# A change to a kernel

A Trainium2 kernel in raw Bass. Each change is traced through the code before it is run; then its result is given, and at the end why.

## The inputs

From the reference program:

~~~python
kernel_name = 'mk_adaln_d1_jaxref_r8_563a82'
_drawn_inputs = setup_inputs
def setup_inputs(seed: int=0):
    np.random.seed(seed)
    _w = jnp.asarray
    def _L0_attn_setup():
        import jax, jax.numpy as jnp
        import numpy as np
        D_HEAD = 64
        MASK_FILL = -1000000.0
        key = jax.random.key(seed)
        ks = jax.random.split(key, 5)
        batch, seq, d_model, n_heads, d_head = (4, 256, 128, 16, D_HEAD)
        bound_qkv = float(np.sqrt(6.0 / (d_model + n_heads * d_head)))
        bound_out = float(np.sqrt(6.0 / (d_head + n_heads * d_model)))
        return {'resid': jax.random.normal(ks[0], (batch, seq, d_model), dtype=jnp.float32), 'W_Q': jax.random.uniform(ks[1], (d_model, n_heads, d_head), jnp.float32, -bound_qkv, bound_qkv), 'W_K': jax.random.uniform(ks[2], (d_model, n_heads, d_head), jnp.float32, -bound_qkv, bound_qkv), 'W_V': jax.random.uniform(ks[3], (d_model, n_heads, d_head), jnp.float32, -bound_qkv, bound_qkv), 'W_out': jax.random.uniform(ks[4], (d_head, n_heads, d_model), jnp.float32, -bound_out, bound_out), 'b_out': jnp.zeros((d_model,), dtype=jnp.float32)}
    _L0_attn_in = _L0_attn_setup()
    def _L0_ffn_setup():
        import jax, jax.numpy as jnp
        import numpy as np
        from jax import lax
        D = 128
        H = 512
        E = 8
        TOPK = 2
        key = jax.random.key(seed)
        ks = jax.random.split(key, 7)
        s = 0.02
        return {'x': jax.random.normal(ks[0], (2, 256, D), dtype=jnp.float32), 'W1': jax.random.normal(ks[1], (E, D, H), dtype=jnp.float32) * s, 'b1': jnp.zeros((E, H), dtype=jnp.float32), 'W2': jax.random.normal(ks[2], (E, H, D), dtype=jnp.float32) * s, 'b2': jnp.zeros((E, D), dtype=jnp.float32), 'Wr': jax.random.normal(ks[3], (D, E), dtype=jnp.float32) * s, 'br': jnp.zeros((E,), dtype=jnp.float32)}
    _L0_ffn_in = _L0_ffn_setup()
    _L0_c = _w((lambda *s: np.random.randn(*s).astype(np.float32) * 0.05)(16, 128))
    _L0_wmod = _w((lambda *s: np.random.randn(*s).astype(np.float32) * 0.05)(128, 6 * 128) * 128 ** (-0.5))
    _d = {'L0_attn_resid': _L0_attn_in['resid'], 'L0_attn_W_Q': _L0_attn_in['W_Q'], 'L0_attn_W_K': _L0_attn_in['W_K'], 'L0_attn_W_V': _L0_attn_in['W_V'], 'L0_attn_W_out': _L0_attn_in['W_out'], 'L0_attn_b_out': _L0_attn_in['b_out'], 'L0_ffn_W1': _L0_ffn_in['W1'], 'L0_ffn_b1': _L0_ffn_in['b1'], 'L0_ffn_W2': _L0_ffn_in['W2'], 'L0_ffn_b2': _L0_ffn_in['b2'], 'L0_ffn_Wr': _L0_ffn_in['Wr'], 'L0_ffn_br': _L0_ffn_in['br'], 'L0_c': _L0_c, 'L0_wmod': _L0_wmod}
    _x0 = _d['L0_attn_resid']
    _d['L0_attn_resid'] = jax.random.normal(jax.random.fold_in(jax.random.key(seed), 1), (16, 512, 128), dtype=_x0.dtype)
    del _x0
    return _d
def setup_inputs(seed=0):
    import zlib
    import numpy as np
    out = dict(_drawn_inputs(seed))
    spreads = {'L0_attn_b_out': (0.0, 0.338),
     'L0_ffn_b1': (0.0, 0.8),
     'L0_ffn_b2': (0.0, 0.487),
     'L0_ffn_br': (0.0, 0.46)}
    factors = {'L0_attn_W_Q': 8.0,
     'L0_attn_W_K': 8.0,
     'L0_attn_W_V': 4.134,
     'L0_attn_W_out': 4.081,
     'L0_ffn_W1': 5.97,
     'L0_ffn_W2': 5.39,
     'L0_ffn_Wr': 3.655}
    for name, (base, spread) in spreads.items():
        noise = np.random.default_rng([zlib.crc32(name.encode()), seed]).standard_normal(out[name].shape)
        drawn = base * np.exp(spread * noise) if base else spread * noise
        out[name] = jnp.asarray(drawn.astype(out[name].dtype))
    for name, factor in factors.items():
        out[name] = (out[name] * factor).astype(out[name].dtype)
    return out
~~~

## The kernel

This version passes the check below. Parts that the changes do not touch are left out, as marked.

~~~python
from contextlib import ExitStack
import concourse.bass as bass
from concourse import mybir
F32 = mybir.dt.float32
F32R = mybir.dt.float32r
ALU = mybir.AluOpType
ACT = mybir.ActivationFunctionType
AX = mybir.AxisListType
ds = bass.ds
P = 128
EPS = 1e-5
NEG = -1e30
BIG = 3e38
GATE_MIN = 0.25
ROW_ORDER = [3, 2, 0, 1]
UNITS = [[3], [2, 0], [1]]
UNIT_END = [1, 3, 4]
ROW_AT = {3: 0, 2: 512, 0: 896, 1: 1024}
ROW_IN_BANK = {3: 0, 2: 0, 0: 384, 1: 0}
HEAD_COLS = 1280
V_CHUNKS = [[0, 1, 2], [3], [4], [5], [6], [7], [], []]
KEY_AT = {0: 0, 1: 512, 3: 896, 2: 1024}
def adaln_moe_kernel(nc, resid, W_Q, W_K, W_V, W_out, b_out, W1, b1, W2, b2, Wr, br, c_in, wmod, out):
    B, S, D = resid.shape
    NH, DH = W_Q.shape[1], W_Q.shape[2]
    E, _, H = W1.shape
    NT = S // P
    NP = NH // 2
    HC = H // P
    QK = NH * DH
    SCALE = float(DH) ** -0.5
    assert D == P and S == 512 and DH == 64 and NP == 8 and E == 8 and HC == 4 and B >= 3
    gates_dram = nc.dram_tensor("gates_dram", (B, 2 * D), F32, kind="Internal").ap()
    with ExitStack() as ctx:
        def sb(name, shape, dt=F32, at=ctx):
            return at.enter_context(nc.sbuf_tensor(name, shape, dt))
        def sem(name):
            return ctx.enter_context(nc.semaphore(name))
        banks = ctx.enter_context(nc.psum_tensor("banks", [P, 8, 512], F32))
        q_bank, k_bank = banks[:, 0, :], banks[:, 1, :]
        s_banks = [banks[:, 2 + i, :] for i in range(3)]
        t_banks = [banks[:, 5 + i, :] for i in range(2)]
        g_bank = banks[:, 7, :]
        x_all = sb("x_all", [P, B * NT, D])
        ident = sb("ident", [P, P])
        mod_cols = sb("mod_cols", [P, 6, B])
# ... lines 47 to 57 left out
        xn = sb("xn", [P, NT, D])
        hf = sb("hf", [P, S])
        def pair(per, b, p):
            return per * NP * b + per * p
        def wait_alone(engine, semaphore, count):
            engine.wait_ge(semaphore, count)
            engine.nop(nofuse=True)
        def batches(engine, body):
            body(0, True, False)
            with engine.Fori(1, B - 1) as b:
                body(b, False, False)
            body(B - 1, False, True)
        def before(b, p):
            return (b, p - 1) if p > 0 else (b - 1, NP - 1)
        def two_before(b, p):
            return before(*before(b, p))
        def after(b, p):
            return (b, p + 1) if p < NP - 1 else (b + 1, 0)
        x_in = sem("x_in")
        with ExitStack() as pa:
# ... lines 78 to 179 left out
                    def _(act):
                        act.wait_ge(cols_ok, 2)
                        act.activation(e_c, c_cols, ACT.Exp, scale=-1.0).then_inc(exp_c, 1)
# ... lines 183 to 214 left out
            z_ps = sem("z_ps")
            v_ps = sem("v_ps")
            lnT_ps = sem("lnT_ps")
            o_ps = sem("o_ps")
            q_hi = sem("q_hi")
            k_hi = sem("k_hi")
            t_act = sem("t_act")
            p_exp = sem("p_exp")
            v_done = sem("v_done")
            h_full = sem("h_full")
            q_lo = sem("q_lo")
            k_lo = sem("k_lo")
# ... lines 227 to 229 left out
            z_done = sem("z_done")
# ... lines 231 to 235 left out
            o_biased = sem("o_biased")
# ... lines 237 to 242 left out
            with nc.Block() as block:
                @block.sync
                def _(sp):
                    def dup(b, p):
                        for h in range(2):
                            src, dst = (0, DH) if h == 0 else (DH, 0)
                            sp.wait_ge(k_hi, pair(2, b, p) + h + 1)
                            sp.dma_start(k_hi2[dst:dst + DH, p % 2, h, :].bitcast(F32),
                                         k_hi2[src:src + DH, p % 2, h, :].bitcast(F32)).then_inc(k_dup[p % 2], 16)
                    def body(b, first, last):
                        if first:
                            dup(0, 0)
                        for p in range(NP):
                            if p == 0 and not last:
                                sp.wait_ge(x_in, 16 * b + 16)
                                sp.dma_start(x_all[:, ds((b + 1) * NT, NT), :],
                                             resid[ds(b + 1, 1)].rearrange("b (t p) d -> p (b t) d", p=P))\
                                    .then_inc(x_in, 16)
                            if not (last and p == NP - 1):
                                dup(*after(b, p))
                    batches(sp, body)
                @block.gpsimd
                def _(pool):
                    def inv_std(b):
                        wait_alone(pool, ln_mv, NT * b + NT)
                        pool.tensor_scalar(var_eps[:, :], meanvar[:, :, 1], EPS, 1.0, ALU.add, ALU.mult)\
                            .then_inc(ln_eps, 1)
                        pool.wait_ge(ln_eps, b + 1)
                        pool.tensor_tensor(rstd[:, :], var_eps[:, :], neg_half[:, :], ALU.pow).then_inc(ln_rstd, 1)
                    inv_std(0)
                    def body(b, first, last):
                        for p in range(NP):
                            if p == 4 and not last:
                                inv_std(b + 1)
                            for h in range(2):
                                wait_alone(pool, rden, pair(2, b, p) + h + 1)
                                for r in ROW_ORDER:
                                    at, n = ROW_AT[r], (r + 1) * P
                                    part = probs[:, p % 2, h, at:at + n]
                                    pool.tensor_scalar(part, part, rdenom[:, p % 2, 4 * h + r:4 * h + r + 1], 1.0,
                                                       ALU.mult, ALU.mult)\
                                        .then_inc(p_norm, 1)
                    batches(pool, body)
                @block.tensor
                def _(pe):
                    def split_product(ps, a, b):
                        pe.matmul(ps, a[0], b[0], start=True, stop=False)
                        pe.matmul(ps, a[1], b[0], start=False, stop=False)
                        return pe.matmul(ps, a[0], b[1], start=False, stop=True)
                    h_cols = (h_hi[:, :], h_lo[:, :])
                    def project(b, p, v_chunks):
                        pe.wait_ge(h_rest, b + 1)
                        if v_chunks is not None:
                            pe.wait_ge(v_done, v_chunks)
                        for w, bank, read in ((wq, q_bank, q_lo), (wk, k_bank, k_lo)):
                            if not isinstance(b, int) or b > 0 or p > 0:
                                pe.wait_ge(read, pair(2, b, p))
                            cols = slice(p * P, (p + 1) * P)
                            split_product(bank, (w[0][:, cols], w[1][:, cols]), h_cols).then_inc(qk_ps, 1)
                    def h_transposes(b):
                        pe.wait_ge(ln_xn, NT * b + NT)
                        for t in range(NT):
                            mm = pe.transpose(g_bank[:, t * P:(t + 1) * P], xn[:, t, :], ident[:, :])
                        mm.then_inc(lnT_ps, 1)
                    def scores(b, p, h, u, begin):
                        if h == 0 and u == 0:
                            pe.wait_ge(q_lo, pair(2, b, p) + 2)
                            pe.wait_ge(k_lo, pair(2, b, p) + 2)
                            pe.wait_ge(k_dup[p % 2], 128 * b + 32 * (p // 2) + 32)
                        if h == 1 or not begin:
                            pe.wait_ge(s_masked, pair(8, b, p) + 4 * (h - 1) + UNIT_END[u])
                        for r in UNITS[u]:
                            n = (r + 1) * P
                            at = ROW_IN_BANK[r]
                            ps = s_banks[u][:, at:at + n]
                            q = q_split[:, p % 2, h, r * P:(r + 1) * P]
                            pe.matmul(ps, q, k_hi2[:, p % 2, h, 0:n], start=True, stop=False)
                            mm = pe.matmul(ps, q, k_rest[:, p % 2, h, 0:n], start=False, stop=True)
                        mm.then_inc(s_ps, 1)
                    T_UNITS = [[(0, 0, r, r * P) for r in range(4)],
# ... lines 323 to 326 left out
                    def transposes(b, p, u, begin):
                        if u == 0:
                            pe.wait_ge(p_norm, pair(8, b, p) + 4)
                        if u == 2:
                            pe.wait_ge(p_norm, pair(8, b, p) + 8)
                        if u == 0 and not begin:
                            pe.wait_ge(t_act, pair(2, b, p))
                        if u == 1 and not begin:
                            pe.wait_ge(t_dve, pair(3, b, p))
                        if u == 2:
                            pe.wait_ge(t_dve, pair(3, b, p) + 1)
                        if u == 3:
                            pe.wait_ge(t_act, pair(2, b, p) + 1)
                        if u == 4:
                            pe.wait_ge(t_dve, pair(3, b, p) + 2)
                        bank = t_banks[(5 * p + u) % 2]
                        for h, c, r, at in T_UNITS[u]:
                            src = ROW_AT[r] + c * P
                            mm = pe.transpose(bank[:, at:at + P], probs[:, p % 2, h, src:src + P], ident[:, :])
                        mm.then_inc(t_ps, 1)
                    def weigh_values(b, p, g_free):
                        pe.wait_ge(t_dve, pair(3, b, p) + 3)
                        pe.wait_ge(t_act, pair(2, b, p) + 2)
                        pe.wait_ge(v_done, 8 * b + 4 + 4 * (p // 4))
                        pe.wait_ge(*g_free)
                        for c in range(NT):
                            for h in range(2):
                                n = S - c * P
                                hc = (2 * p + h) * DH
                                mm = pe.matmul(g_bank[h * DH:(h + 1) * DH, c * P:S], v_sb[:, c, hc:hc + DH],
                                               probs_T[:, h, KEY_AT[c]:KEY_AT[c] + n], start=(c == 0), stop=(c == NT - 1))
                        mm.then_inc(z_ps, 1)
                    def values(b, i):
                        t, half = i % 4, i // 4
                        if i > 0:
                            pe.wait_ge(v_done, 8 * b + i - 1)
                        toks, cols = slice(t * P, (t + 1) * P), slice(half * 512, half * 512 + 512)
                        split_product((q_bank, k_bank)[i % 2], (h_hi[:, toks], h_lo[:, toks]),
                                      (wv[0][:, cols], wv[1][:, cols])).then_inc(v_ps, 1)
                    def project_out(b):
                        pe.wait_ge(z_done, pair(1, b, NP))
                        for t in range(NT):
                            for p in range(NP):
                                mm = pe.matmul(g_bank[:, t * P:(t + 1) * P], z_T[:, p, t * P:(t + 1) * P], wo[:, p, :],
                                               start=(p == 0), stop=(p == NP - 1))
                        mm.then_inc(o_ps, 1)
                    def body(b, first, last):
                        if first:
                            h_transposes(0)
                            project(0, 0, None)
                        for p in range(NP):
                            begin = first and p == 0
                            prev, prev2 = before(b, p), two_before(b, p)
                            scores(b, p, 0, 0, begin)
                            if not (first and p < 2):
                                if first and p == 2:
                                    g_free = (h_full, 1)
                                elif p == 7 and not last:
                                    g_free = (h_full, b + 2)
                                elif p == 2:
                                    g_free = (o_biased, b)
                                else:
                                    g_free = (z_done, pair(1, *prev2))
                                weigh_values(*prev2, g_free)
                            scores(b, p, 0, 1, begin)
                            if not begin:
                                transposes(*prev, 0, first and p == 1)
                            scores(b, p, 0, 2, begin)
                            if not begin:
                                transposes(*prev, 1, first and p == 1)
                            if not (last and p == NP - 1):
                                project(*after(b, p), 8 * b + V_CHUNKS[p - 1][-1] + 1 if p > 0 and V_CHUNKS[p - 1] else None)
                            if p == 6 and not last:
                                pe.wait_ge(z_done, pair(1, b, p) - 1)
                                h_transposes(b + 1)
                            for u in range(3):
                                if not begin:
                                    transposes(*prev, 2 + u, False)
                                scores(b, p, 1, u, begin)
                            for i in V_CHUNKS[p]:
                                pe.wait_ge(q_lo, pair(2, b, p) + 4)
                                pe.wait_ge(k_lo, pair(2, b, p) + 4)
                                values(b, i)
                            if p == 1 and not first:
                                project_out(b - 1)
                    batches(pe, body)
                    end = B - 1
                    weigh_values(end, NP - 2, (z_done, pair(1, end, NP - 2)))
                    for u in range(5):
                        transposes(end, NP - 1, u, False)
                    weigh_values(end, NP - 1, (z_done, pair(1, end, NP - 1)))
                    project_out(end)
                @block.scalar
                def _(act):
                    def h_evac(b):
                        act.wait_ge(lnT_ps, b + 1)
                        if not isinstance(b, int) or b > 0:
                            act.wait_ge(h_rest, b)
                        act.activation(hf[:, :], g_bank, ACT.Identity, bias=mod_cols[:, 0, ds(b, 1)],
                                       scale=mod_cols[:, 1, ds(b, 1)]).then_inc(h_full, 1)
                    def round_qk(b, p, reused):
                        for n, (dst, bank, done) in enumerate(((q_split, q_bank, q_hi), (k_hi2, k_bank, k_hi))):
                            act.wait_ge(qk_ps, pair(2, b, p) + n + 1)
                            if reused and n == 0:
                                act.wait_ge(s_ps, pair(6, b, p) - 6)
                            for h in range(2):
                                half = slice(h * DH, (h + 1) * DH)
                                act.activation(dst[half, p % 2, h, :], bank[half, :], ACT.Copy).then_inc(done, 1)
                    def evac_T(b, p, u, begin):
                        act.wait_ge(t_ps, pair(5, b, p) + u + 1)
                        if not begin:
                            act.wait_ge(z_ps, pair(1, b, p))
                        act.activation(probs_T[:, u // 2, 512:1024], t_banks[(5 * p + u) % 2], ACT.Copy)\
                            .then_inc(t_act, 1)
                    def exponentials(b, p, h, rows):
                        for r in rows:
                            i = 4 * h + ROW_ORDER.index(r)
                            at, n, col = ROW_AT[r], (r + 1) * P, 4 * h + r
                            act.wait_ge(s_masked, pair(8, b, p) + i + 1)
                            part = probs[:, p % 2, h, at:at + n]
                            act.activation(part, part, ACT.Exp, bias=neg_max[:, p % 2, col:col + 1], scale=-1.0,
                                           accum_out=denom[:, p % 2, col:col + 1]).then_inc(p_exp, 1)
                    h_evac(0)
                    round_qk(0, 0, False)
                    def body(b, first, last):
                        for p in range(NP):
                            begin = first and p == 0
                            prev = before(b, p)
                            exponentials(b, p, 0, [3, 2, 0])
                            if not begin:
                                evac_T(*prev, 1, first and p == 1)
                            exponentials(b, p, 0, [1])
                            if not (last and p == NP - 1):
                                round_qk(*after(b, p), not begin)
                            if p == 6 and not last:
                                h_evac(b + 1)
                            if not begin:
                                evac_T(*prev, 3, False)
                            exponentials(b, p, 1, [3, 2, 0, 1])
                            for i in V_CHUNKS[p]:
                                act.wait_ge(v_ps, 8 * b + i + 1)
                                act.activation(v_sb[:, i % 4, (i // 4) * 512:(i // 4) * 512 + 512],
                                               (q_bank, k_bank)[i % 2], ACT.Copy).then_inc(v_done, 1)
                    batches(act, body)
                    evac_T(B - 1, NP - 1, 1, False)
                    evac_T(B - 1, NP - 1, 3, False)
                @block.vector
                def _(dve):
                    def ln_stats(b):
                        dve.wait_ge(x_in, 16 * b + 16)
                        for t in range(NT):
                            dve.bn_stats(stats[:, t, :], x_all[:, ds(b * NT + t, 1), :].rearrange("p a d -> p (a d)"))\
                                .then_inc(ln_stat, 1)
                        for t in range(NT):
                            wait_alone(dve, ln_stat, NT * b + t + 1)
                            dve.bn_aggr(meanvar[:, t, :], stats[:, t, :]).then_inc(ln_mv, 1)
                    def ln_apply(b):
                        dve.wait_ge(ln_rstd, b + 1)
                        if not isinstance(b, int) or b > 0:
                            dve.wait_ge(lnT_ps, b)
                        for t in range(NT):
                            dve.tensor_scalar(xn[:, t, :], x_all[:, ds(b * NT + t, 1), :].rearrange("p a d -> p (a d)"),
                                              meanvar[:, t, 0:1], rstd[:, t:t + 1], ALU.subtract, ALU.mult)\
                                .then_inc(ln_xn, 1)
                    def split_h(b):
                        dve.wait_ge(h_full, b + 1)
                        if not isinstance(b, int) or b > 0:
                            dve.wait_ge(qk_ps, pair(2, b, 0))
                        dve.tensor_copy(h_hi[:, :], hf[:, :]).then_inc(h_rounded, 1)
                        dve.wait_ge(h_rounded, b + 1)
                        dve.tensor_tensor(h_lo[:, :], hf[:, :], h_hi[:, :].bitcast(F32), ALU.subtract).then_inc(h_rest, 1)
                    def rest_qk(b, p):
                        for h in range(2):
                            own, other = slice(h * DH, (h + 1) * DH), slice((1 - h) * DH, (2 - h) * DH)
                            dve.wait_ge(q_hi, pair(2, b, p) + h + 1)
                            dve.tensor_tensor(q_split[other, p % 2, h, :], q_bank[own, :],
                                              q_split[own, p % 2, h, :].bitcast(F32), ALU.subtract).then_inc(q_lo, 1)
                        for h in range(2):
                            own = slice(h * DH, (h + 1) * DH)
                            dve.wait_ge(k_hi, pair(2, b, p) + h + 1)
                            dve.tensor_tensor(k_rest[own, p % 2, h, :], k_bank[own, :],
                                              k_hi2[own, p % 2, h, :].bitcast(F32), ALU.subtract).then_inc(k_lo, 1)
                    def evac_T(b, p, u, begin):
                        dve.wait_ge(t_ps, pair(5, b, p) + u + 1)
                        if not begin:
                            dve.wait_ge(z_ps, pair(1, b, p))
                        bank = t_banks[(5 * p + u) % 2]
                        if u < 4:
                            dst, src = probs_T[:, u // 2, 0:512], bank
                        else:
                            dst, src = probs_T[:, :, 1024:1280], bank.rearrange("p (h n) -> p h n", h=2)
                        dve.tensor_copy(dst, src).then_inc(t_dve, 1)
                    def mask_and_max(b, p, h, u, early):
                        if h == 0 and u == 0 and not early:
                            wait_alone(dve, t_ps, pair(5, b, p) - 5)
                        wait_alone(dve, s_ps, pair(6, b, p) + 3 * h + u + 1)
                        for r in UNITS[u]:
                            at, n, col = ROW_AT[r], (r + 1) * P, ROW_IN_BANK[r]
                            dve.tensor_tensor_reduce(out=probs[:, p % 2, h, at:at + n], in0=s_banks[u][:, col:col + n],
                                                     in1=mask_w[:, 512 - n:512], scale=-SCALE, scalar=BIG,
                                                     op0=ALU.add, op1=ALU.min,
                                                     accum_out=neg_max[:, p % 2, 4 * h + r:4 * h + r + 1])\
                                .then_inc(s_masked, 1)
                    def invert_sums(b, p, h):
                        dve.wait_ge(p_exp, pair(8, b, p) + 4 * h + 4)
                        dve.reciprocal(rdenom[:, p % 2, 4 * h:4 * h + 4], denom[:, p % 2, 4 * h:4 * h + 4])\
                            .then_inc(rden, 1)
                    def evac_z(b, p):
                        dve.wait_ge(z_ps, pair(1, b, p) + 1)
                        dve.tensor_copy(z_T[:, p, :], g_bank).then_inc(z_done, 1)
                    def add_bias(b):
                        dve.wait_ge(o_ps, b + 1)
                        dve.tensor_tensor(attn[:, :, :], g_bank.rearrange("p (t d) -> p t d", t=NT),
                                          bo_b[:, :].unsqueeze(1).broadcast_to([P, NT, D]), ALU.add).then_inc(o_biased, 1)
                    def add_attention(b):
                        dve.wait_ge(o_biased, b + 1)
                        dve.tensor_tensor(attn[:, :, :], attn[:, :, :],
                                          gate_a[:, ds(b, 1), :].broadcast_to([P, NT, D]), ALU.mult).then_inc(o_gated, 1)
                        dve.wait_ge(o_gated, b + 1)
                        xs = x_all[:, ds(b * NT, NT), :]
                        dve.tensor_tensor(xs, xs, attn[:, :, :], ALU.add).then_inc(x_mid, 1)
                    ln_stats(0)
                    ln_apply(0)
                    split_h(0)
                    rest_qk(0, 0)
                    def body(b, first, last):
                        for p in range(NP):
                            begin = first and p == 0
                            early = first and p < 2
                            prev, prev2 = before(b, p), two_before(b, p)
                            if p == 2 and not first:
                                add_bias(b - 1)
                            mask_and_max(b, p, 0, 0, early)
                            if not begin:
                                invert_sums(*prev, 1)
                            if not early:
                                evac_z(*prev2)
                            mask_and_max(b, p, 0, 1, early)
                            if not begin:
                                evac_T(*prev, 0, first and p == 1)
                            mask_and_max(b, p, 0, 2, early)
                            if not (last and p == NP - 1):
                                rest_qk(*after(b, p))
                            invert_sums(b, p, 0)
                            if p == 6 and not last:
                                split_h(b + 1)
                            if not begin:
                                evac_T(*prev, 2, False)
                            mask_and_max(b, p, 1, 0, early)
                            mask_and_max(b, p, 1, 1, early)
                            if not begin:
                                evac_T(*prev, 4, False)
                            mask_and_max(b, p, 1, 2, early)
                            if p == 2 and not first:
                                add_attention(b - 1)
                            if p == 3 and not last:
                                ln_stats(b + 1)
                            if p == 5 and not last:
                                ln_apply(b + 1)
                    batches(dve, body)
                    end = B - 1
                    invert_sums(end, NP - 1, 1)
                    evac_z(end, NP - 2)
                    for u in (0, 2, 4):
                        evac_T(end, NP - 1, u, False)
# ... lines 592 to 594 left out
        with ExitStack() as pb:
# ... lines 596 to 624 left out
            with nc.Block() as block:
                @block.sync
                def _(sp):
                    sp.dma_start(w1_raw, W1.rearrange("e d h -> d e h")).then_inc(load_w1, 16)
                    sp.dma_start(w2_sb[:, :, :, :], W2.rearrange("e (c p) d -> p e c d", p=P)).then_inc(load_w2, 16)
                    sp.wait_ge(load_w2, 16)
                @block.vector
                def _(dve):
                    CHAIN = 7 + NT
# ... lines 634 to 684 left out
                def _(pool):
                    with pool.Fori(0, B) as b:
                        wait_alone(pool, r_mv, NT * b + NT)
                        pool.tensor_scalar(var_eps[:, :], meanvar[:, :, 1], EPS, 1.0, ALU.add, ALU.mult).then_inc(r_eps, 1)
                        pool.wait_ge(r_eps, b + 1)
                        pool.tensor_tensor(rstd[:, :], var_eps[:, :], neg_half[:, :], ALU.pow).then_inc(r_rstd, 1)
                @block.scalar
                def _(act):
                    with act.Fori(0, B) as b:
                        act.wait_ge(r_T_ps, b + 1)
                        act.activation(hf[:, :], banks[:, 0, :], ACT.Identity, bias=mod_cols[:, 3, ds(b, 1)],
                                       scale=mod_cols[:, 4, ds(b, 1)]).then_inc(r_full, 1)
                        act.wait_ge(r_shift, b + 1)
                        act.activation(expd[:, :, :], shifted[:, :, :], ACT.Exp).then_inc(r_exp, 1)
# ... lines 699 to 744 left out
                    def body(b, first, last):
                        for e in range(E):
                            first_layer(b, e, first and e == 0)
                            if e > 0:
                                second_layer(b, e - 1, first and e < 3)
                        second_layer(b, E - 1, False)
                    batches(pe, body)
                @block.scalar
                def _(act):
                    def body(b, first, last):
                        for e in range(E):
                            if not (first and e < 2):
                                act.wait_ge(y_ps, E * b + e - 1)
                            for c in range(HC):
                                act.wait_ge(hid_ps, HC * (E * b + e) + c + 1)
                                act.activation(hidden[:, e % 2, c, :], banks[:, c, :], ACT.Gelu,
                                               bias=b1_cols[:, e * HC + c:e * HC + c + 1]).then_inc(hid, 1)
                    batches(act, body)
                @block.vector
                def _(dve):
                    def body(b, first, last):
                        if not first:
                            dve.wait_ge(y_out, b)
                        for e in range(E):
                            dve.wait_ge(y_ps, E * b + e + 1)
                            for t in range(NT):
                                y = banks[:, 4 + e % 2, t * P:(t + 1) * P]
                                w = wts[:, ds(b * NT + t, 1), e:e + 1].rearrange("p a e -> p (a e)")
                                if e == 0:
                                    dve.tensor_scalar(acc[:, t, :], y, w, None, ALU.mult).then_inc(y_acc, 1)
                                else:
                                    dve.wait_ge(y_acc, NT * (E * b + e - 1) + t + 1)
                                    dve.scalar_tensor_tensor(out=acc[:, t, :], in0=y, scalar=w, in1=acc[:, t, :],
                                                             op0=ALU.mult, op1=ALU.add).then_inc(y_acc, 1)
                        dve.wait_ge(y_acc, NT * E * b + NT * E)
                        dve.tensor_tensor(acc[:, :, :], acc[:, :, :],
                                          gate_b[:, ds(b, 1), :].broadcast_to([P, NT, D]), ALU.mult).then_inc(y_gated, 1)
                        dve.wait_ge(y_gated, b + 1)
                        if not first:
                            dve.wait_ge(stored, 16 * b)
                        dve.tensor_tensor(y_result[:, :, :], acc[:, :, :], x_all[:, ds(b * NT, NT), :], ALU.add)\
                            .then_inc(y_out, 1)
                    batches(dve, body)
                @block.sync
                def _(sp):
                    def body(b, first, last):
                        sp.wait_ge(y_out, b + 1)
                        sp.dma_start(out[ds(b, 1)].rearrange("b (t p) d -> p (b t) d", p=P), y_result[:, :, :])\
                            .then_inc(stored, 16)
                    batches(sp, body)
                    sp.wait_ge(stored, 16 * B)
_INS = ["L0_attn_resid", "L0_attn_W_Q", "L0_attn_W_K", "L0_attn_W_V", "L0_attn_W_out", "L0_attn_b_out",
        "L0_ffn_W1", "L0_ffn_b1", "L0_ffn_W2", "L0_ffn_b2", "L0_ffn_Wr", "L0_ffn_br", "L0_c", "L0_wmod"]
def kernel(**inputs):
# ... lines 799 to 804 left out
    for name in _INS:
        a = _np.ascontiguousarray(inputs[name])
        arrays[f"in_{name}_dram"] = a
        args.append(nc.dram_tensor(f"in_{name}_dram", a.shape, _mybir.dt.from_np(a.dtype), kind="ExternalInput").ap())
    shape = inputs["L0_attn_resid"].shape
    args.append(nc.dram_tensor("out_0_dram", shape, _mybir.dt.from_np(_np.dtype("float32")), kind="ExternalOutput").ap())
# ... lines 811 to 814 left out
~~~

## The check

Each version is built for the chip and then run in the instruction-level simulator with its race detector on. The run must end, and the outputs must be finite and agree with the reference within bounds. A version can fail by a data race, a semaphore race, a deadlock, NaN or inf, wrong values, a read of memory that it has not written, or a refusal by the build. The simulator fills memory that was never written with NaN and refuses most reads of bytes that still belong to an earlier tile.

## Change 1, to the kernel above

~~~diff
--- before.py
+++ after.py
@@ -18,7 +18,7 @@
 ROW_AT = {3: 0, 2: 512, 0: 896, 1: 1024}
 ROW_IN_BANK = {3: 0, 2: 0, 0: 384, 1: 0}
 HEAD_COLS = 1280
-V_CHUNKS = [[0, 1, 2], [3], [4], [5], [6], [7], [], []]
+V_CHUNKS = [[0, 1], [2, 3], [4], [5], [6], [7], [], []]
 KEY_AT = {0: 0, 1: 512, 3: 896, 2: 1024}
 def adaln_moe_kernel(nc, resid, W_Q, W_K, W_V, W_out, b_out, W1, b1, W2, b2, Wr, br, c_in, wmod, out):
     B, S, D = resid.shape
@@ -71,6 +71,8 @@
             return (b, p - 1) if p > 0 else (b - 1, NP - 1)
         def two_before(b, p):
             return before(*before(b, p))
+        def three_before(b, p):
+            return before(*two_before(b, p))
         def after(b, p):
             return (b, p + 1) if p < NP - 1 else (b + 1, 0)
         x_in = sem("x_in")
@@ -272,7 +274,7 @@
                     inv_std(0)
                     def body(b, first, last):
                         for p in range(NP):
-                            if p == 4 and not last:
+                            if p == 5 and not last:
                                 inv_std(b + 1)
                             for h in range(2):
                                 wait_alone(pool, rden, pair(2, b, p) + h + 1)
@@ -290,10 +292,10 @@
                         pe.matmul(ps, a[1], b[0], start=False, stop=False)
                         return pe.matmul(ps, a[0], b[1], start=False, stop=True)
                     h_cols = (h_hi[:, :], h_lo[:, :])
-                    def project(b, p, v_chunks):
+                    def project(b, p, banks_free):
                         pe.wait_ge(h_rest, b + 1)
-                        if v_chunks is not None:
-                            pe.wait_ge(v_done, v_chunks)
+                        if banks_free is not None:
+                            pe.wait_ge(*banks_free)
                         for w, bank, read in ((wq, q_bank, q_lo), (wk, k_bank, k_lo)):
                             if not isinstance(b, int) or b > 0 or p > 0:
                                 pe.wait_ge(read, pair(2, b, p))
@@ -302,7 +304,7 @@
                     def h_transposes(b):
                         pe.wait_ge(ln_xn, NT * b + NT)
                         for t in range(NT):
-                            mm = pe.transpose(g_bank[:, t * P:(t + 1) * P], xn[:, t, :], ident[:, :])
+                            mm = pe.transpose(q_bank[:, t * P:(t + 1) * P], xn[:, t, :], ident[:, :])
                         mm.then_inc(lnT_ps, 1)
                     def scores(b, p, h, u, begin):
                         if h == 0 and u == 0:
@@ -344,11 +346,12 @@
                             src = ROW_AT[r] + c * P
                             mm = pe.transpose(bank[:, at:at + P], probs[:, p % 2, h, src:src + P], ident[:, :])
                         mm.then_inc(t_ps, 1)
-                    def weigh_values(b, p, g_free):
+                    def weigh_values(b, p):
                         pe.wait_ge(t_dve, pair(3, b, p) + 3)
                         pe.wait_ge(t_act, pair(2, b, p) + 2)
                         pe.wait_ge(v_done, 8 * b + 4 + 4 * (p // 4))
-                        pe.wait_ge(*g_free)
+                        if not isinstance(b, int) or b > 0 or p > 0:
+                            pe.wait_ge(z_done, pair(1, b, p))
                         for c in range(NT):
                             for h in range(2):
                                 n = S - c * P
@@ -356,20 +359,23 @@
                                 mm = pe.matmul(g_bank[h * DH:(h + 1) * DH, c * P:S], v_sb[:, c, hc:hc + DH],
                                                probs_T[:, h, KEY_AT[c]:KEY_AT[c] + n], start=(c == 0), stop=(c == NT - 1))
                         mm.then_inc(z_ps, 1)
-                    def values(b, i):
+                    def values(b, p, i):
                         t, half = i % 4, i // 4
+                        pe.wait_ge((q_lo, k_lo)[i % 2], pair(2, b, p) + 4)
                         if i > 0:
                             pe.wait_ge(v_done, 8 * b + i - 1)
                         toks, cols = slice(t * P, (t + 1) * P), slice(half * 512, half * 512 + 512)
                         split_product((q_bank, k_bank)[i % 2], (h_hi[:, toks], h_lo[:, toks]),
                                       (wv[0][:, cols], wv[1][:, cols])).then_inc(v_ps, 1)
-                    def project_out(b):
-                        pe.wait_ge(z_done, pair(1, b, NP))
-                        for t in range(NT):
-                            for p in range(NP):
-                                mm = pe.matmul(g_bank[:, t * P:(t + 1) * P], z_T[:, p, t * P:(t + 1) * P], wo[:, p, :],
-                                               start=(p == 0), stop=(p == NP - 1))
-                        mm.then_inc(o_ps, 1)
+                    def project_out(b, t):
+                        if t == 0:
+                            pe.wait_ge(z_done, pair(1, b, NP))
+                            pe.wait_ge(k_lo, pair(2, b, NP) + 8 if b is not end else pair(2, b, NP))
+                        for p in range(NP):
+                            mm = pe.matmul(k_bank[:, t * P:(t + 1) * P], z_T[:, p, t * P:(t + 1) * P], wo[:, p, :],
+                                           start=(p == 0), stop=(p == NP - 1))
+                        if t == NT - 1:
+                            mm.then_inc(o_ps, 1)
                     def body(b, first, last):
                         if first:
                             h_transposes(0)
@@ -378,51 +384,57 @@
                             begin = first and p == 0
                             prev, prev2 = before(b, p), two_before(b, p)
                             scores(b, p, 0, 0, begin)
+                            if not (last and p == NP - 1):
+                                if p > 0 and V_CHUNKS[p - 1]:
+                                    banks_free = (v_done, 8 * b + V_CHUNKS[p - 1][-1] + 1)
+                                else:
+                                    banks_free = None
+                                if p == 3 and not first:
+                                    pe.wait_ge(o_biased, b)
+                                project(*after(b, p), banks_free)
+                            scores(b, p, 0, 1, begin)
+                            scores(b, p, 0, 2, begin)
                             if not (first and p < 2):
-                                if first and p == 2:
-                                    g_free = (h_full, 1)
-                                elif p == 7 and not last:
-                                    g_free = (h_full, b + 2)
-                                elif p == 2:
-                                    g_free = (o_biased, b)
-                                else:
-                                    g_free = (z_done, pair(1, *prev2))
-                                weigh_values(*prev2, g_free)
-                            scores(b, p, 0, 1, begin)
+                                weigh_values(*prev2)
+                            out_tiles = list(range(NT)) if p == 2 and not first else []
                             if not begin:
                                 transposes(*prev, 0, first and p == 1)
-                            scores(b, p, 0, 2, begin)
-                            if not begin:
                                 transposes(*prev, 1, first and p == 1)
-                            if not (last and p == NP - 1):
-                                project(*after(b, p), 8 * b + V_CHUNKS[p - 1][-1] + 1 if p > 0 and V_CHUNKS[p - 1] else None)
+                            scores(b, p, 1, 0, begin)
+                            if not begin:
+                                transposes(*prev, 2, False)
+                            for i in V_CHUNKS[p]:
+                                values(b, p, i)
                             if p == 6 and not last:
-                                pe.wait_ge(z_done, pair(1, b, p) - 1)
+                                pe.wait_ge(q_lo, pair(2, b, p) + 4)
                                 h_transposes(b + 1)
-                            for u in range(3):
-                                if not begin:
-                                    transposes(*prev, 2 + u, False)
-                                scores(b, p, 1, u, begin)
-                            for i in V_CHUNKS[p]:
-                                pe.wait_ge(q_lo, pair(2, b, p) + 4)
-                                pe.wait_ge(k_lo, pair(2, b, p) + 4)
-                                values(b, i)
-                            if p == 1 and not first:
-                                project_out(b - 1)
+                            if out_tiles:
+                                project_out(b - 1, out_tiles.pop(0))
+                            scores(b, p, 1, 1, begin)
+                            if not begin:
+                                transposes(*prev, 3, False)
+                            if out_tiles:
+                                project_out(b - 1, out_tiles.pop(0))
+                            scores(b, p, 1, 2, begin)
+                            if not begin:
+                                transposes(*prev, 4, False)
+                            for t in out_tiles:
+                                project_out(b - 1, t)
+                    end = B - 1
                     batches(pe, body)
-                    end = B - 1
-                    weigh_values(end, NP - 2, (z_done, pair(1, end, NP - 2)))
+                    weigh_values(end, NP - 2)
                     for u in range(5):
                         transposes(end, NP - 1, u, False)
-                    weigh_values(end, NP - 1, (z_done, pair(1, end, NP - 1)))
-                    project_out(end)
+                    weigh_values(end, NP - 1)
+                    for t in range(NT):
+                        project_out(end, t)
                 @block.scalar
                 def _(act):
                     def h_evac(b):
                         act.wait_ge(lnT_ps, b + 1)
                         if not isinstance(b, int) or b > 0:
                             act.wait_ge(h_rest, b)
-                        act.activation(hf[:, :], g_bank, ACT.Identity, bias=mod_cols[:, 0, ds(b, 1)],
+                        act.activation(hf[:, :], q_bank, ACT.Identity, bias=mod_cols[:, 0, ds(b, 1)],
                                        scale=mod_cols[:, 1, ds(b, 1)]).then_inc(h_full, 1)
                     def round_qk(b, p, reused):
                         for n, (dst, bank, done) in enumerate(((q_split, q_bank, q_hi), (k_hi2, k_bank, k_hi))):
@@ -452,21 +464,22 @@
                         for p in range(NP):
                             begin = first and p == 0
                             prev = before(b, p)
-                            exponentials(b, p, 0, [3, 2, 0])
-                            if not begin:
-                                evac_T(*prev, 1, first and p == 1)
-                            exponentials(b, p, 0, [1])
                             if not (last and p == NP - 1):
                                 round_qk(*after(b, p), not begin)
-                            if p == 6 and not last:
-                                h_evac(b + 1)
-                            if not begin:
-                                evac_T(*prev, 3, False)
-                            exponentials(b, p, 1, [3, 2, 0, 1])
+                            exponentials(b, p, 0, ROW_ORDER)
+                            if not begin:
+                                evac_T(*prev, 1, first and p == 1)
+                            exponentials(b, p, 1, [3])
                             for i in V_CHUNKS[p]:
                                 act.wait_ge(v_ps, 8 * b + i + 1)
                                 act.activation(v_sb[:, i % 4, (i // 4) * 512:(i // 4) * 512 + 512],
                                                (q_bank, k_bank)[i % 2], ACT.Copy).then_inc(v_done, 1)
+                            if p == 6 and not last:
+                                h_evac(b + 1)
+                            exponentials(b, p, 1, [2, 0])
+                            if not begin:
+                                evac_T(*prev, 3, False)
+                            exponentials(b, p, 1, [1])
                     batches(act, body)
                     evac_T(B - 1, NP - 1, 1, False)
                     evac_T(B - 1, NP - 1, 3, False)
@@ -495,17 +508,16 @@
                         dve.tensor_copy(h_hi[:, :], hf[:, :]).then_inc(h_rounded, 1)
                         dve.wait_ge(h_rounded, b + 1)
                         dve.tensor_tensor(h_lo[:, :], hf[:, :], h_hi[:, :].bitcast(F32), ALU.subtract).then_inc(h_rest, 1)
-                    def rest_qk(b, p):
-                        for h in range(2):
-                            own, other = slice(h * DH, (h + 1) * DH), slice((1 - h) * DH, (2 - h) * DH)
-                            dve.wait_ge(q_hi, pair(2, b, p) + h + 1)
-                            dve.tensor_tensor(q_split[other, p % 2, h, :], q_bank[own, :],
-                                              q_split[own, p % 2, h, :].bitcast(F32), ALU.subtract).then_inc(q_lo, 1)
-                        for h in range(2):
-                            own = slice(h * DH, (h + 1) * DH)
-                            dve.wait_ge(k_hi, pair(2, b, p) + h + 1)
-                            dve.tensor_tensor(k_rest[own, p % 2, h, :], k_bank[own, :],
-                                              k_hi2[own, p % 2, h, :].bitcast(F32), ALU.subtract).then_inc(k_lo, 1)
+                    def rest_q(b, p, h):
+                        own, other = slice(h * DH, (h + 1) * DH), slice((1 - h) * DH, (2 - h) * DH)
+                        dve.wait_ge(q_hi, pair(2, b, p) + h + 1)
+                        dve.tensor_tensor(q_split[other, p % 2, h, :], q_bank[own, :],
+                                          q_split[own, p % 2, h, :].bitcast(F32), ALU.subtract).then_inc(q_lo, 1)
+                    def rest_k(b, p, h):
+                        own = slice(h * DH, (h + 1) * DH)
+                        dve.wait_ge(k_hi, pair(2, b, p) + h + 1)
+                        dve.tensor_tensor(k_rest[own, p % 2, h, :], k_bank[own, :],
+                                          k_hi2[own, p % 2, h, :].bitcast(F32), ALU.subtract).then_inc(k_lo, 1)
                     def evac_T(b, p, u, begin):
                         dve.wait_ge(t_ps, pair(5, b, p) + u + 1)
                         if not begin:
@@ -536,7 +548,7 @@
                         dve.tensor_copy(z_T[:, p, :], g_bank).then_inc(z_done, 1)
                     def add_bias(b):
                         dve.wait_ge(o_ps, b + 1)
-                        dve.tensor_tensor(attn[:, :, :], g_bank.rearrange("p (t d) -> p t d", t=NT),
+                        dve.tensor_tensor(attn[:, :, :], k_bank.rearrange("p (t d) -> p t d", t=NT),
                                           bo_b[:, :].unsqueeze(1).broadcast_to([P, NT, D]), ALU.add).then_inc(o_biased, 1)
                     def add_attention(b):
                         dve.wait_ge(o_biased, b + 1)
@@ -548,43 +560,54 @@
                     ln_stats(0)
                     ln_apply(0)
                     split_h(0)
-                    rest_qk(0, 0)
+                    for h in range(2):
+                        rest_q(0, 0, h)
+                    for h in range(2):
+                        rest_k(0, 0, h)
                     def body(b, first, last):
                         for p in range(NP):
                             begin = first and p == 0
                             early = first and p < 2
-                            prev, prev2 = before(b, p), two_before(b, p)
-                            if p == 2 and not first:
+                            prev = before(b, p)
+                            has_next = not (last and p == NP - 1)
+                            if not (first and p < 3):
+                                evac_z(*three_before(b, p))
+                            if not begin:
+                                invert_sums(*prev, 1)
+                            if p == 3 and not first:
                                 add_bias(b - 1)
                             mask_and_max(b, p, 0, 0, early)
-                            if not begin:
-                                invert_sums(*prev, 1)
-                            if not early:
-                                evac_z(*prev2)
+                            if has_next:
+                                rest_q(*after(b, p), 0)
                             mask_and_max(b, p, 0, 1, early)
+                            if has_next:
+                                rest_q(*after(b, p), 1)
+                            mask_and_max(b, p, 0, 2, early)
+                            if has_next:
+                                rest_k(*after(b, p), 0)
                             if not begin:
                                 evac_T(*prev, 0, first and p == 1)
-                            mask_and_max(b, p, 0, 2, early)
-                            if not (last and p == NP - 1):
-                                rest_qk(*after(b, p))
+                            if has_next:
+                                rest_k(*after(b, p), 1)
+                            mask_and_max(b, p, 1, 0, early)
                             invert_sums(b, p, 0)
+                            if not begin:
+                                evac_T(*prev, 2, False)
                             if p == 6 and not last:
                                 split_h(b + 1)
-                            if not begin:
-                                evac_T(*prev, 2, False)
-                            mask_and_max(b, p, 1, 0, early)
                             mask_and_max(b, p, 1, 1, early)
+                            mask_and_max(b, p, 1, 2, early)
                             if not begin:
                                 evac_T(*prev, 4, False)
-                            mask_and_max(b, p, 1, 2, early)
-                            if p == 2 and not first:
+                            if p == 3 and not first:
                                 add_attention(b - 1)
-                            if p == 3 and not last:
+                            if p == 4 and not last:
                                 ln_stats(b + 1)
                             if p == 5 and not last:
                                 ln_apply(b + 1)
                     batches(dve, body)
                     end = B - 1
+                    evac_z(end, NP - 3)
                     invert_sums(end, NP - 1, 1)
                     evac_z(end, NP - 2)
                     for u in (0, 2, 4):
~~~

### Trace

1. The diff in order.
- `V_CHUNKS`: value chunk 2 moves from p=0 to p=1.
- `three_before`: index arithmetic only.
- Pool: `inv_std(b + 1)` moves from p=4 to p=5 (`ln_mv`, `ln_rstd`).
- `project`: takes a (semaphore, count) pair for `q_bank` and `k_bank`.
- `h_transposes`, `h_evac`: move from `g_bank` to `q_bank`.
- `weigh_values`: always waits on `z_done`.
- `values`: waits on one of `q_lo`, `k_lo`.
- `project_out`: one tile per call, into `k_bank`.
- PE body: `project` early, `project_out` spread over p=2, `o_biased` wait at p=3.
- ACT body: `round_qk` first, value copies and `h_evac` moved.
- DVE: `rest_qk` split in four; `add_bias` reads `k_bank`; `evac_z` runs three pairs behind; `add_bias` and `add_attention` at p=3; `ln_stats` at p=4; tail gains `evac_z(end, NP - 3)`.

2. Value chunks. At p=0, `values(b,0,0)` uses bank q after `q_lo` ≥ 16b+4, and `values(b,0,1)` uses bank k after `k_lo` ≥ 16b+4; both mean pair (b,1) has been read out. At p=1, i=2 waits `v_done` ≥ 8b+1 and i=3 waits 8b+2, so each bank's earlier chunk has been copied. `project(b,3)` at p=2 waits `v_done` ≥ 8b+4, and `weigh_values(b,0)` at p=2 waits 8b+4 too. Chunk 4 at p=2 overwrites half 1 of `v_sb`. Its last reader, `weigh_values(b-1,7)`, is issued at p=1, and matmuls complete in program order, so `v_ps` covers it. Closed.

3. Layer norm. DVE runs `ln_stats(b+1)` at the end of p=4, Pool runs `inv_std(b+1)` at p=5 and DVE runs `ln_apply(b+1)` at the end of p=5. Pool reaches p=5 after the normalisation of (b,4,1), whose `rden` DVE gives at the start of its p=5. No cycle. `h_transposes(b+1)` at p=6 waits `ln_xn` and `q_lo` ≥ 16b+16, which is pair (b,7) read out of `q_bank`. The next writer, `project(b+1,0)` at p=7, waits `h_rest` ≥ b+2, which follows `h_full`. `split_h(b+1)` waits `qk_ps` ≥ 16b+16, after all chunks that read `h_hi`. Closed.

4. Does the early `round_qk` overwrite live halves? For (b,p+1) it waits `s_ps` ≥ 6(8b+p+1)-6 = 6(8b+p), all scores of (b,p-1), the last readers of that parity. DVE's `rest_q` and `rest_k` follow through `q_hi` and `k_hi`. Closed.

5. Deadlock in the new order. PE at p=3 issues `scores(b,3,0,0)`, then waits `o_biased` ≥ b. DVE at p=3 needs only `z_ps` of (b,0), `p_exp` of (b,2,1) and `o_ps` ≥ b, all coming from p=2 work. `weigh_values(b,p-2)` waits `z_done` ≥ 8b+p-2, given by DVE's first `evac_z` at p. DVE `evac_T(prev,0)` waits `z_ps` ≥ 8b+p-1, given by that `weigh_values`, which PE issues before the transposes. No cycle appears.

6. `project_out` and `k_bank`. For b-1 the count is 16(b-1)+16+8 = 16b+8, exactly `rest_k` of (b,3), projected at the start of p=2. Chunk 4 uses bank q, so nothing else enters bank k until `project(b,4)`, which waits `o_biased`. For `end` the same object is passed, so the count is 16·15+16 = 256, the total. With i=14 `b is not end` is true. Closed.

7. `project_out` also reads `z_T[:, p, ...]`, for all eight p, once per tile. Its `z_done` ≥ 8(b-1)+8 = 8b covers the writes. Who next overwrites `z_T[:, 0, :]`? `evac_z(b,0)`, the first statement of DVE's p=3, since `three_before(b,3)` is (b,0). The buffer is indexed by pair alone, with no batch parity.

8. Is that write held behind the last read? PE's order at p=2 for b=1: `weigh_values(1,0)` (raising `z_ps` to 9), transposes 0 and 1, scores (1,0), transpose unit 2, chunk 4, `project_out(0,0)`, scores (1,1), transpose unit 3, `project_out(0,1)`, scores (1,2), transpose unit 4, then `project_out(0,2)` and `project_out(0,3)`. Only tile 3 increments `o_ps`.

9. DVE's order for b=1: at the end of p=2, `mask_and_max(1,2,1,2)` waits for scores (1,2), and `evac_T(1,1,4)` waits `t_ps` ≥ 5·9+5 = 50, transpose unit 4. Both precede tiles 2 and 3 on PE. At p=3 comes `evac_z(1,0)`: `dve.wait_ge(z_ps, 9)`, already met, then `tensor_copy(z_T[:, 0, :], g_bank)`. `invert_sums` and `add_bias(0)` with `wait_ge(o_ps, 1)` come only afterwards.

10. Could an earlier wait cover it indirectly? `s_ps`, `t_ps` and `z_ps` all come from instructions before tile 2. ACT and Pool results consumed by DVE before this point come from (1,2,0) or earlier, and neither engine waits on `o_ps`. The only semaphore raised by or after tiles 2 and 3 is `o_ps`, or work of PE's p=3. So PE's reads of `z_T[:, 0, 256:384]` and `[384:512]` are unordered with DVE's write of all 512 columns. The Trainium skill's architecture page says engines run in parallel and synchronise only through semaphores, so nothing else holds the copy back. The old body ran `add_bias(b - 1)`, with its `o_ps` wait, before `evac_z(b,0)`; the move drops that edge.

11. Does the tail share it? `evac_z(end,5)`, `(end,6)` and `(end,7)` precede `project_out(end)`, which waits `z_done` ≥ 128, and no later batch rewrites `z_T`. Only batches 1 to B-1 have the hazard.

12. Attention banks. `evac_z(b,p)` reads `g_bank` and the next `weigh_values` waits for it; `g_bank` has no other user in the attention block now. `add_bias` reads `k_bank` after `o_ps`. These close.

13. Weighing: the banks, counts and order of waits hold, and no deadlock shows. The fault left is the write-after-read on `z_T[:, 0, :]`, first met at b=1, p=3. The missing edge exists on every schedule. Wrong sums could also follow if the copy lands before tiles 2 and 3 read, but the race detector should report first. The forecast is a data race.

Verdict before the run: it fails with a data race (chance of passing: 4 in 100).

### Result

The version failed with a data race.

~~~text
RaceCondition: Single-core race (core 0)
WRITE(z_T) without proper synchronization with prior op READ(z_T) which is PE instruction #594, but this WRITE is only synchronized with PE instructions through #593.
Prior Instruction I-1652 :  PE Matmult out=[dt.float32@banks_set+768:[[4096, 128], [1, 128]]] in=[dt.float32@wo_set:[[1024, 128], [1, 128]], dt.float32@z_T_set+256:[[4096, 128], [1, 128]]] start_tensor_calc=True stop_tensor_calc=False tile_size=(128, 128) tile_position=(0, 0) 
Current Instruction I-4594 : DVE TensorCopy wait:S[z_ps]>=R[DVE_tmp_4557] out=[dt.float32@z_T_set:[[4096, 128], [1, 512]]] in=[dt.float32@banks_set+3584:[[4096, 128], [1, 512]]]  update:S[z_done]++1
~~~

## Trying a fix

Steps 7 to 10 already found this fault: DVE's copy waiting on `z_ps` is `evac_z`, PE #594 reads `z_T` from column 256, so tile 2, and only `o_ps` covers it. The repair can put `add_bias(b - 1)`'s `o_ps` wait before `evac_z(b, 0)`; moving it up suffices.

~~~diff
--- before.py
+++ after.py
@@ -571,10 +571,10 @@
                             prev = before(b, p)
                             has_next = not (last and p == NP - 1)
+                            if p == 3 and not first:
+                                add_bias(b - 1)
                             if not (first and p < 3):
                                 evac_z(*three_before(b, p))
                             if not begin:
                                 invert_sums(*prev, 1)
-                            if p == 3 and not first:
-                                add_bias(b - 1)
                             mask_and_max(b, p, 0, 0, early)
                             if has_next:
~~~

`o_ps` ≥ b follows tile 3 and so every read of `z_T` for batch b-1, before pair 0 is copied again. The earlier wait risks a cycle, but PE's p=2 work needs `z_done` ≥ 8b, `k_lo` ≥ 16b+8 and masks and copies that DVE finishes by p=2. `o_biased` also comes earlier. A second fault, hidden by the early stop, is the main remaining risk; the recounted bank handovers hold, so a pass is likely. Chance of passing: 89 in 100.

The patched version passed the check.

The run confirms that the race on `z_T` is gone and that no deadlock appears in the simulator; the patched version was not run on a chip. The patch cures the fault. It gives up the overlap of `evac_z(b, 0)` and `invert_sums` with the last `project_out` tiles at p=3, and keeps the rest of change 1. "only `o_ps` covers it" is too narrow: as step 10 says, PE's p=3 work also follows those reads, so a wait on its `s_ps` would cover them too.

## Why change 1 failed

The rule is that an engine's write must wait, itself or through a chain of other waits, for a count raised by another engine's last read of the buffer, or by a later compute instruction or drain of that engine. Here `z_T` is indexed by pair alone, and only tile 3 raises `o_ps`. Before change 1, `add_bias(b - 1)` stood ahead of `evac_z(*prev2)` at p=2, so its wait protected slot 0.

A chip has the same hole: the Trainium skill's architecture page says engines synchronise only through semaphores, so tiles 2 and 3 could read the new batch's values (not run).

The trace in hindsight. The forecast was right, and steps 7 to 10 decided it.

One phrase of step 1 is too wide: `weigh_values` does not always wait on `z_done`, since its condition skips the wait for pair (0,0), which does no harm. Step 10 is wrong that the ACT results DVE has consumed all come from (1,2,0) or earlier: at p=2 the `rest_q` and `rest_k` calls for pair (1,3) wait for ACT's `q_hi` and `k_hi` of that pair. That pair is projected at the start of PE's p=2, ahead of `project_out`, so the conclusion holds. Step 11 rested partly on left-out lines: it lists "`(end,7)`" among the tail's copies, but the printed tail stops at the `evac_T` loop.

The trace named no second fault. The patched version moves one DVE call and touches neither the order of PE work nor the bank moves, so its pass supports the conclusions of steps 2 to 6 and 12 in the simulator.

To carry over. When a buffer's overwrite is moved ahead of the statement holding the reader's completion wait, list the waits the writer has already passed and check that one of them, itself or through other waits, comes by or after the last read.
